# A change to a kernel

A Trainium2 kernel in raw Bass. Each change is traced through the code before it is run; then its result is given, and at the end why.

## The inputs

From the reference program:

~~~python
kernel_name = 'mk_macaron_d1_jaxref_r4_7463c1'
~~~

The reference program's inputs, by name, type and shape:

~~~text
L0_attn_x: float32 [4, 1024, 256]
L0_attn_Wq: float32 [256, 256]
L0_attn_bq: float32 [256]
L0_attn_Wk: float32 [256, 256]
L0_attn_bk: float32 [256]
L0_attn_Wv: float32 [256, 256]
L0_attn_bv: float32 [256]
L0_attn_Wo: float32 [256, 256]
L0_attn_bo: float32 [256]
L0_attn_J_attn: float32 [16, 16, 16]
L0_attn_lambda_attn: float32 []
L0_ffn_Wg: float32 [256, 8]
L0_ffn_W_in: float32 [8, 256, 1024]
L0_ffn_W_out: float32 [8, 512, 256]
~~~

## The kernel

This version passes the check below. Parts that the changes do not touch are left out, as marked.

~~~python
from contextlib import ExitStack
import concourse.bass as bass
from concourse import mybir
F32 = mybir.dt.float32
F32R = mybir.dt.float32r
BF16 = mybir.dt.bfloat16
I32 = mybir.dt.int32
ALU = mybir.AluOpType
ACT = mybir.ActivationFunctionType
AX = mybir.AxisListType
P = 128
BATCH, SEQ, D = 4, 1024, 256
TOK = BATCH * SEQ
NT = TOK // P
KD = D // P
EXP, TOPK, FF = 8, 2, 512
CAP = 1280
ST = CAP // P
KF = FF // P
NK = TOPK * NT
SLOTS = EXP * ST
NOWHERE = 1 << 20
LN_EPS = 1e-5
CHUNKS = [(0, 512), (512, 512), (1024, 256)]
class Kit:
# ... lines 26 to 33 left out
    def part(self, eng):
        eng.sem_inc(self.step_sem("parted"), 1)
    def sb(self, name, shape, dt=F32, ctx=None):
        return (ctx or self.ctx).enter_context(self.nc.sbuf_tensor(name, shape, dt))
# ... lines 38 to 44 left out
        for sems in self.kept.values():
            for sem in sems:
                eng.sem_clear(sem)
    def sem(self, name):
        return self.ctx.enter_context(self.nc.semaphore(name))
    def sems(self, prefix, names):
        return [self.sem(f"{prefix}_{n}") for n in names.split()]
def chain(kit, eng, sem):
    def link(ins):
        kit.steps[sem] = kit.steps.get(sem, 0) + 1
        ins.then_inc(kit.step_sem(sem), 1)
        eng.wait_ge(kit.step_sem(sem), kit.steps[sem])
    return link
def loop_chain(kit, eng, sem, i, steps):
    start = kit.steps.get(sem, 0)
    def link(ins):
        link.done += 1
        ins.then_inc(kit.step_sem(sem), 1)
        eng.wait_ge(kit.step_sem(sem), i * steps + (start + link.done))
    link.done = 0
    return link
def loop_done(kit, sem, link, trips, steps):
    assert link.done == steps
    kit.steps[sem] = kit.steps.get(sem, 0) + trips * steps
# ... lines 69 to 72 left out
        "before_bf": kit.sb("before_bf", [P, P], BF16),
        "ones_bf": kit.sb("ones_bf", [P, P], BF16),
        "mask": kit.sb("mask", [P, QC]),
        "rank": kit.sb("rank", [P, EXP]),
        "rank_i": kit.sb("rank_i", [P, EXP], I32),
        "spots": kit.sb("spots", [P, P]),
        "spots_i": kit.sb("spots_i", [P, P], I32),
        "lane": kit.sb("lane", [P, 1]),
        "lane_i": kit.sb("lane_i", [P, 1], I32),
        "before_tile": kit.sb("before_tile", [NK, NK]),
        "wg": kit.sb("wg", [P, KD, EXP]),
        "x": kit.sb("x_res", [P, NT * D]),
        "stats": kit.sb("stats", [P, NT, 6]),
# ... lines 86 to 91 left out
HP = 32
PACK = 6 * HD
KT = SEQ // P
QC = 512
ZEROS = TOPK * TOK // (8 * P)
def tile_stats(nc, c, t):
# ... lines 98 to 128 stand in the diff
            nc.gpsimd.memset(c["blank"][:], 0.0).then_inc(blank_ready, 1)
            for name, v in (("ident", 0.0), ("before_bf", 1.0), ("ones_bf", 1.0),
                            ("mask", 0.0), ("before_tile", 1.0)):
                link(nc.gpsimd.memset(c[name][:], v))
            link(nc.gpsimd.affine_select(out=c["ident"][:], in_=c["ident"][:], compare_op=ALU.not_equal, fill=1.0,
# ... lines 134 to 138 left out
            link(nc.gpsimd.iota(rank_i[:], pattern=[[-1, EXP]], base=EXP, channel_multiplier=0))
            link(nc.gpsimd.tensor_copy(c["rank"][:], rank_i[:]))
            link(nc.gpsimd.affine_select(out=c["before_tile"][:], in_=c["before_tile"][:], compare_op=ALU.is_ge, fill=0.0,
                                         base=-1, pattern=[[1, NK]], channel_multiplier=-1))
            link(nc.gpsimd.iota(c["spots_i"][:], pattern=[[1, P]], base=0, channel_multiplier=0))
# ... lines 144 to 150 stand in the diff
    link(nc.vector.tensor_scalar(mean, mean, 0.5, None, ALU.mult))
    link(nc.vector.tensor_tensor(a, me, mo, ALU.subtract))
    link(nc.vector.tensor_tensor(a, a, a, ALU.mult))
# ... lines 154 to 160 stand in the diff
    link(nc.vector.tensor_scalar(b, b, -0.5, 1.5, ALU.mult, ALU.add))
    link(nc.vector.tensor_tensor(rstd, a, b, ALU.mult))
NIN, NOUT = KD * 2 * FF, KF * D
W_PARTS = [(z * NIN // 2, (z + 1) * NIN // 2) for z in range(2)] + [(NIN, NIN + NOUT)]
def expert_weights(kit, ctx, r):
    sb = lambda n, dt=F32: kit.sb(f"e{r}_{n}", [P, NIN + NOUT], dt, ctx)
    whole = lambda n: kit.sb(f"e{r}_{n}", [P, SLOTS], I32, ctx)
# ... lines 168 to 189 stand in the diff
        mean, rstd = sb("mean", [P, NT]), sb("rstd", [P, NT])
        tmp = [sb(f"tmp{i}", [P, NT]) for i in range(3)]
# ... lines 192 to 205 stand in the diff
        tp = [ps(f"tp{u}", [P, 512]) for u in range(R)]
# ... lines 207 to 213 stand in the diff
            "tiles_added ranked numbered is_made lane_made within_made column_made piece_read listed list_ready rows_out w_loaded w_split w_rest")
        with nc.Block() as block:
            @block.sync
            def _(sp):
                load_weights(nc.sync, held, w_in_dram, w_out_dram, 0, w_loaded)
                for q in range(NT // 4):
                    sp.wait_ge(normed, (q + 1) * 4)
                    sp.dma_start(xn_dram.rearrange("(t p) d -> p t d", p=P)[:, q * 4:(q + 1) * 4, :],
                                 xn[:, q * 4 * D:(q + 1) * 4 * D].rearrange("p (t d) -> p t d", d=D)).then_inc(rows_out, 16)
                sp.wait_ge(c["zeroed"], 16 * ZEROS)
            @block.gpsimd
            def _(pool):
# ... lines 226 to 244 stand in the diff
                    nc.vector.tensor_tensor(prob[:], lg[i], wide(den[:]), ALU.subtract).then_inc(centred, 1)
                    dve.wait_ge(powered, i + 1)
                    link(nc.vector.reduce_sum(den[:], prob[:], AX.X))
                    link(nc.vector.reciprocal(den[:], den[:]))
# ... lines 249 to 299 stand in the diff
                link(nc.vector.tensor_scalar(second[:], tile, float(NT + 1), -float(TOK), ALU.is_ge, ALU.mult))
                link(nc.vector.tensor_scalar(row[:], tile, float(P), -float(P), ALU.mult, ALU.add))
                link(nc.vector.tensor_tensor(row[:], row[:], lane, ALU.add))
# ... lines 303 to 319 stand in the diff
                        act.wait_ge(logits_done, t - R + 1)
                    nc.scalar.copy(xnT[t % R][:].rearrange("p k q -> p (k q)"), tp[t % R][:, 0:D]).then_inc(xnT_ready, 1)
# ... lines 322 to 327 stand in the diff
                for t in range(U + AHEAD, U + AHEAD + R):
                    turn(t)
                act.wait_ge(w_loaded, 32)
# ... lines 331 to 342 stand in the diff
                    pe.wait_ge(normed, t + 1)
                    if t >= R:
                        pe.wait_ge(xnT_ready, t - R + 1)
                    for k in range(KD):
                        last = nc.tensor.transpose(tp[t % R][:, k * P:(k + 1) * P], xn[:, t * D + k * P:t * D + (k + 1) * P], c["ident"][:])
                    last.then_inc(tposed, 1)
                def project(t):
                    pe.wait_ge(xnT_ready, t + 1)
# ... lines 351 to 382 stand in the diff
        ps = lambda n, s: kit.ps(f"e{r}_{n}", s, ctx)
        w_raw, w_hi, w_lo = held["raw"], held["hi"], held["lo"]
        slots, slots_in, y_row = held["slots"], held["slots_in"], held["y_row"]
        s_hi, s_lo = sb("s_hi", [P, KD, CAP], F32R), sb("s_lo", [P, KD, CAP], F32R)
# ... lines 387 to 390 left out
        res = [sb(f"res{u}", [P, D]) for u in range(4)]
        tp = ps("tp", [P, KD, 512])
        a_ps = [ps(f"a{u}", [P, 512]) for u in range(2)]
        g_ps = [ps(f"g{u}", [P, 512]) for u in range(2)]
        o_ps = [ps(f"o{u}", [P, 512]) for u in range(2)]
        (w_loaded, w_split, w_rest, s_tposed, s_hi_done, s_lo_done, a_done, g_done, gelu_done, hid_done,
# ... lines 397 to 403 stand in the diff
        HID0, O0, RES0, Y0 = 2, 2 * ST, 2, 16
        RB = len(res)
        sent_in = lambda q, n: len([m for m in range(n) if m % RB == q])
        BODY = 2 * ST
# ... lines 408 to 416 left out
        with nc.Block() as block:
            @block.sync
            def _(sp):
                sp.sem_inc(w_rest, NW)
                for e in range(1, EXP):
                    sp.wait_ge(w_rest, e * NW)
                    load_weights(nc.sync, held, w_in_dram, w_out_dram, e, w_loaded)
# ... lines 424 to 434 stand in the diff
                        pool.wait_ge(res_ready, e * ST + j + 1 + RES0)
                        kit.part(pool)
                        b = e % 2 * ST + j
                        at = e * ST + j
                        nc.gpsimd.indirect_dma_start(ydram, bass.IndirectOffsetOnAxis(ap=y_row[:, at:at + 1], axis=0), res[b % RB][:], None,
                                                     bounds_check=last_row, oob_is_err=False).then_inc(y_sent[b % RB], 16)
                for e in range(EXP):
# ... lines 442 to 449 stand in the diff
                    pool.wait_ge(y_sent[q], Y0 + EXP // 2 * SENT)
            @block.vector
            def _(dve):
                dve.sem_inc(o_done, O0)
                def slots_lo(e, ci):
                    c0, n = CHUNKS[ci]
                    dve.wait_ge(s_hi_done, e * NC + ci + 1)
                    nc.vector.tensor_tensor(s_lo[:, :, c0:c0 + n], tp[:, :, 0:n],
                                            s_hi[:, :, c0:c0 + n].bitcast(F32), ALU.subtract).then_inc(s_lo_done, 1)
                def body(i, u, more):
                    e = i * 2 + u
                    def hidden(ci):
                        n = CHUNKS[ci][1]
                        h = (u * NC + ci) % 2
                        c0 = CHUNKS[ci - 2][0] + CHUNKS[ci - 2][1] - (0 if ci >= 2 else CAP)
                        dve.wait_ge(o_done, e * ST + c0 // P + O0)
                        for f in range(KF):
# ... lines 467 to 471 left out
                            nc.vector.tensor_tensor(hid[q][:, 0:n], act_a[q][:, 0:n], g_ps[q][:, 0:n],
                                                    ALU.mult).then_inc(hid_done, 1)
# ... lines 474 to 476 left out
                            nc.vector.tensor_tensor(h_lo[h][:, f, 0:n], hid[q][:, 0:n],
                                                    h_hi[h][:, f, 0:n].bitcast(F32), ALU.subtract).then_inc(h_lo_done, 1)
                    def weights_rest(z):
                        a, b = W_PARTS[z]
                        dve.wait_ge(w_split, e * NW + z + 1)
                        nc.vector.tensor_tensor(w_lo[1 - u][:, a:b], w_raw[:, a:b], w_hi[1 - u][:, a:b].bitcast(F32),
                                                ALU.subtract).then_inc(w_rest, 1)
# ... lines 484 to 499 left out
            def _(act):
                act.sem_inc(hid_done, HID0)
                act.sem_inc(h_lo_done, HID0)
                def slots_hi(e, ci):
                    c0, n = CHUNKS[ci]
                    act.wait_ge(s_tposed, e * NC + ci + 1)
                    nc.scalar.copy(s_hi[:, :, c0:c0 + n], tp[:, :, 0:n]).then_inc(s_hi_done, 1)
                def body(i, u, more):
# ... lines 508 to 516 left out
                    def results(ci):
                        c0, n = CHUNKS[ci]
                        for j in range(c0 // P, (c0 + n) // P):
# ... lines 520 to 522 left out
                            act.wait_ge(y_sent[b % RB], Y0 + SENT * i + b // RB * 16)
                            nc.scalar.copy(res[b % RB][:], o_ps[(u * ST + j) % 2][:, 0:D]).then_inc(res_ready, 1)
                    def weights_high(z):
                        a, b = W_PARTS[z]
                        if z == 0:
                            act.wait_ge(w_loaded, (e + 1) * 32)
                            act.wait_ge(o_done, e * ST + O0)
                        nc.scalar.copy(w_hi[1 - u][:, a:b], w_raw[:, a:b]).then_inc(w_split, 1)
# ... lines 531 to 549 left out
                in_turn(nc.scalar, body)
            @block.tensor
            def _(pe):
                pe.sem_inc(s_lo_done, 1)
# ... lines 554 to 561 stand in the diff
                            at = (c0 // P + j) * D + k * P
                            last = nc.tensor.transpose(tp[:, k, j * P:(j + 1) * P], slots[u][:, at:at + P], c["ident"][:])
                    last.then_inc(s_tposed, 1)
                def body(i, u, more):
                    e = i * 2 + u
                    def up(ci):
                        c0, n = CHUNKS[ci]
                        pe.wait_ge(s_lo_done, e * NC + ci + 2)
                        if ci == 0:
                            pe.wait_ge(w_rest, (e + 1) * NW)
                        for f in range(KF):
# ... lines 573 to 575 left out
                            for half, bank, done in ((0, a_ps, a_done), (KF, g_ps, g_done)):
                                terms = [(w, s, k) for k in range(KD)
                                         for w, s in ((w_hi[u], s_hi), (w_hi[u], s_lo), (w_lo[u], s_hi))]
                                for z, (w, s, k) in enumerate(terms):
                                    last = nc.tensor.matmul(bank[q][:, 0:n], w_in_at(w, k, half + f),
                                                            s[:, k, c0:c0 + n], start=(z == 0),
                                                            stop=(z == len(terms) - 1))
                                last.then_inc(done, 1)
                    def down(ci):
                        c0, n = CHUNKS[ci]
                        h = (u * NC + ci) % 2
                        pe.wait_ge(h_lo_done, e * NC * KF + (ci + 1) * KF + HID0)
                        for j in range(n // P):
# ... lines 589 to 592 left out
                            for z, (w, s, k) in enumerate(terms):
                                last = nc.tensor.matmul(o_ps[(u * ST + c0 // P + j) % 2][:, 0:D],
# ... lines 595 to 612 left out
def combine(kit, c, r, ydram, gates, out_dram, proj=None):
    nc, x = kit.nc, c["x"]
    U, NB = 4, 4
    with ExitStack() as ctx:
        y = [kit.sb(f"c{r}_y{u}", [P, TOPK, U, D], F32, ctx) for u in range(NB)]
        scaled, first, mixed, stored, stats_done = kit.sems_again("combine", "scaled first mixed stored stats_done")
        y_in = kit.sems_again("combine_y_in", "0 1 2 3")
        gate = lambda k, t: gates[:].rearrange("p k t -> p (k t)")[:, bass.ds(t + k * NT, 1)]
        with nc.Block() as block:
            @block.sync
            def _(sp):
# ... lines 624 to 647 left out
            def _(pool):
                with nc.gpsimd.Fori(0, NT // U // NB) as i:
                    for u in range(NB):
                        s = i * NB + u
                        pool.wait_ge(scaled, (s + 1) * U)
                        kit.part(pool)
                        xs = x[:, bass.ds(s * (U * D), U * D)]
                        nc.gpsimd.tensor_tensor(xs, xs, y[u][:, 0, :, :].rearrange("p t d -> p (t d)"), ALU.add).then_inc(first, 1)
            @block.vector
            def _(dve):
# ... lines 658 to 674 left out
                    nc.vector.tensor_tensor(proj["lo"][:], proj["raw"][:], proj["hi"][:].bitcast(F32), ALU.subtract).then_inc(proj["split"], 1)
                    nc.vector.tensor_scalar(proj["bias"][:, 2, :], proj["bias"][:, 0, :], 0.25, None, ALU.mult).then_inc(proj["split"], 1)
            @block.scalar
            def _(act):
                with nc.scalar.Fori(0, NT // U // NB) as i:
                    for u in range(NB):
                        s = i * NB + u
                        act.wait_ge(y_in[u], (i + 1) * 16 * TOPK)
                        for v in range(U):
                            nc.scalar.activation(y[u][:, 0, v, :], y[u][:, 0, v, :], ACT.Copy, scale=gate(0, s * U + v)).then_inc(scaled, 1)
                if proj is not None:
                    act.wait_ge(proj["in"], proj["loads"] * 16)
                    nc.scalar.copy(proj["hi"][:], proj["raw"][:]).then_inc(proj["split"], 1)
PROJ_W = 3 * KD * D
def projections(kit, ctx, w):
    sb = lambda n, s, dt=F32: kit.sb(f"q_{n}", s, dt, ctx)
    proj = {"w": w, "raw": sb("w_raw", [P, PROJ_W + KD * P]), "loads": 3 + 2 * KD + 2 + 1,
            "hi": sb("w_hi", [P, PROJ_W + KD * P], F32R), "lo": sb("w_lo", [P, PROJ_W + KD * P], F32R),
# ... lines 693 to 711 left out
    for t, to, at, n in ((qp, 0, 0, 4 * HD), (qp, 4 * HD, 0, 2 * HD), (kp, 0, 4 * HD, 2 * HD), (kp, 2 * HD, 4 * HD, 4 * HD)):
# ... lines 713 to 722 left out
    U = QC // P
    with ExitStack() as ctx:
        sb = lambda n, s, dt=F32: kit.sb(f"q_{n}", s, dt, ctx)
        ps = lambda n, s: kit.ps(f"q_{n}", s, ctx)
        mean, rstd = sb("mean", [P, NT]), sb("rstd", [P, NT])
        tmp = [sb(f"tmp{i}", [P, NT]) for i in range(3)]
# ... lines 729 to 789 left out
            def _(pool):
                nc.gpsimd.memset(vals[:], 0.0).then_inc(v_ready, 1)
                pool.wait_ge(v_ready, 1)
                nc.gpsimd.memset(vals[:, :, :, HD:HD + 1], 1.0).then_inc(v_ready, 1)
                with nc.gpsimd.Fori(0, 2 * BATCH) as i:
                    for g in range(KD):
                        for n, (name, hi, lo) in enumerate((("q", Q_HI, Q_LO), ("k", K_HI, K_LO), ("tk", TK_HI, TK_LO))):
                            pool.wait_ge(hi_done, i * 10 + g * 5 + (1, 3, 4)[n])
                            nc.gpsimd.tensor_tensor(pack[g][:, lo, :], full[name][g][:], pack[g][:, hi, :].bitcast(F32),
                                                    ALU.subtract).then_inc(pool_lo, 1)
# ... lines 800 to 937 left out
EARLY = (BATCH - 1) * HEADS * 2
def of_heads(o_dram):
    return o_dram.rearrange("g (j r) (a c) -> (g j) r a c", j=GH, a=2)
def attend(kit, c, packs, v_dram, o_dram, inv_dram, bo_dram, group, group_in):
    nc, x = kit.nc, c["x"]
    GROUPS = BATCH * NG
    NB = 3
# ... lines 945 to 952 left out
    UNITS = [(0, 0), (3, 0), (1, 0), (4, 0), (2, 0), (5, 0), (4, 1), (6, 0), (5, 1), (7, 0), (6, 1), (7, 1)]
    NU = len(UNITS)
    with ExitStack() as ctx:
        sb = lambda n, s, dt=F32: kit.sb(f"a_{n}", s, dt, ctx)
        ps = lambda n, s: kit.ps(f"a_{n}", s, ctx)
        tiles = [group] + [group_tiles(kit, ctx, u) for u in range(1, NB)]
# ... lines 959 to 966 left out
        sums = sb("sums", [EARLY, QC])
        s_ps = [ps(f"s{u}", [P, 2 * QC]) for u in range(2)]
        NM = 3
# ... lines 970 to 982 left out
        TURNS = {7: (0, 0), 13: (0, 1), 19: (0, 2), 1: (-1, 3)}
# ... lines 984 to 1014 left out
        with nc.Block() as block:
# ... lines 1016 to 1143 left out
            def _(pe):
# ... lines 1145 to 1191 left out
                def body(i, u, left):
                    g = i * NB + u
                    for s in range(NS):
                        for j in range(GH):
# ... lines 1196 to 1204 left out
                            if s:
                                blocks = STEPS[s - 1][1]
                                when = {1: (3,), 2: (1, 3), 3: (2, 3)}[len(blocks)]
                                part = {j_: blocks[n:n + 1] if n + 1 < len(when) else blocks[n:] for n, j_ in enumerate(when)}.get(j)
# ... lines 1209 to 1227 left out
def project_out(kit, c, o_dram, inv_dram, wo_dram):
    nc, x = kit.nc, c["x"]
    U = QC // P
    with ExitStack() as ctx:
        wo = kit.sb("p_wo", [P, KD, D], F32, ctx)
        sums = kit.sb("p_sums", [P, QC], F32, ctx)
        o, inv, mean = ([kit.sb(f"p_{n}{u}", [P, KD, QC], F32, ctx) for u in range(2)] for n in ("o", "inv", "mean"))
        NY = U
        y_ps = [kit.ps(f"p_y{u}", [P, QC], ctx) for u in range(NY)]
        wo_in, sums_in, inverted, inv_out, averaged, y_done, y_read, stats_done = kit.sems(
# ... lines 1238 to 1241 left out
        with nc.Block() as block:
            @block.sync
            def _(sp):
# ... lines 1245 to 1266 left out
            def _(dve):
                dve.wait_ge(sums_in, 16)
                nc.vector.reciprocal(sums[EARLY:, :], sums[EARLY:, :]).then_inc(inverted, 1)
                with nc.vector.Fori(0, BATCH) as b:
                    def add(half):
                        for u in range(U):
                            t = (b * 2 + half) * U + u
                            dve.wait_ge(y_done, 2 * U + t + 1)
                            xt = x[:, bass.ds(t * D, D)]
                            nc.vector.tensor_tensor(xt, y_ps[u % NY][:, 0:D], xt, ALU.add).then_inc(y_read, 1)
                        for u in range(U):
                            t = (b * 2 + half) * U + u
                            dve.wait_ge(y_read, NY + t + 1)
                            tile_stats(nc, c, t).then_inc(stats_done, 1)
                    add(0)
                    add(1)
                dve.wait_ge(stats_done, NT)
            @block.gpsimd
            def _(pool):
                pool.sem_inc(y_done, 2 * U)
                with nc.gpsimd.Fori(0, BATCH) as b:
                    for half in range(2):
                        pool.wait_ge(o_in[half], (b + 1) * NL * 16)
                        kit.part(pool)
                        pool.wait_ge(y_done, (b * 2 + half + 1) * U)
                        nc.gpsimd.tensor_tensor(mean[half][:], o[half][:], inv[half][:], ALU.mult).then_inc(averaged, 1)
            @block.tensor
            def _(pe):
                pe.wait_ge(wo_in, 16)
                pe.sem_inc(y_read, NY)
                with nc.tensor.Fori(0, BATCH) as b:
                    for half in range(2):
                        i = b * 2 + half
                        pe.wait_ge(averaged, i + 1 + 2)
                        for u in range(U):
                            t = i * U + u
                            pe.wait_ge(y_read, t + 1)
                            for k in range(KD):
                                last = nc.tensor.matmul(y_ps[u % NY][:, 0:D], mean[half][:, k, u * P:(u + 1) * P], wo[:, k, :],
                                                        start=(k == 0), stop=(k == KD - 1))
                            last.then_inc(y_done, 1)
def program(nc, x, w, out):
    with ExitStack() as ctx:
        kit = Kit(nc, ctx)
        c = constants(kit)
# ... lines 1312 to 1319 stand in the diff
        inv_dram = scratch("inverse_sums", (P, QC))
# ... lines 1321 to 1328 stand in the diff
            mixture(0)
        with ExitStack() as attention:
            group = group_tiles(kit, attention, 0)
            group_in = kit.sem("a_loaded_0")
# ... lines 1333 to 1366 left out
~~~

## The check

Each version is built for the chip and then run in the instruction-level simulator with its race detector on. The run must end, and the outputs must be finite and agree with the reference within bounds. A version can fail by a data race, a semaphore race, a deadlock, NaN or inf, wrong values, a read of memory that it has not written, or a refusal by the build. The simulator fills memory that was never written with NaN and refuses most reads of bytes that still belong to an earlier tile. The race detector takes semaphore waits and drains, with what follows from them, as order. Queue order serves between TensorE's matmuls and transposes, except in the row-tile case below; on another engine it does not order a compute instruction's write after an earlier compute instruction's read, whatever the distance. It also counts as data races, when nothing orders them, two engines on one PSUM bank and 32-partition quadrant, reads included; two matmuls from different row tiles of one tiling mode into one bank and quadrant; and two Pool instructions in which different Q7 cores both read or both write the same 16 partitions, the cores being counted from each operand's start partition. A wait on an engine's compute instruction covers its earlier compute instructions. Most reads of SBUF or PSUM bytes last written under another tensor's name are refused, padding included.

## Change 1, to the kernel above

~~~diff
--- before.py
+++ after.py
@@ -98,31 +98,23 @@
     return nc.vector.bn_stats(c["stats"][:].rearrange("p t s -> p (t s)")[:, bass.ds(t * 6, 6)], c["x"][:, bass.ds(t * D, D)])
 def build_constants(kit, c, x_dram, wg_dram, ydram):
     nc = kit.nc
-    stats_done, wg_in, blank_ready = kit.sems("const", "stats_done wg_in blank_ready")
+    wg_in, blank_ready = kit.sems("const", "wg_in blank_ready")
     c["zeroed"] = kit.sem("zeroed")
-    x_in = kit.sems("const_x_in", "0 1 2 3")
+    c["x_in"] = kit.sems("const_x_in", "0 1 2 3")
     rank_i = c["rank_i"]
     with nc.Block() as block:
         @block.sync
         def _(sp):
             xv = x_dram.rearrange("(t p) d -> p t d", p=P)
+            sp.dma_start(c["wg"][:], wg_dram.rearrange("(k p) e -> p k e", p=P)).then_inc(wg_in, 16)
             for q in range(4):
                 n = NT // 4
                 sp.dma_start(c["x"][:, q * n * D:(q + 1) * n * D].rearrange("p (t d) -> p t d", d=D),
-                             xv[:, q * n:(q + 1) * n, :]).then_inc(x_in[q], 16)
-            sp.dma_start(c["wg"][:], wg_dram.rearrange("(k p) e -> p k e", p=P)).then_inc(wg_in, 16)
+                             xv[:, q * n:(q + 1) * n, :]).then_inc(c["x_in"][q], 16)
             sp.wait_ge(blank_ready, 1)
             for q in range(ZEROS):
                 sp.dma_start(ydram[q * 8 * P:(q + 1) * 8 * P, :].rearrange("(p j) c -> p (j c)", p=P), c["blank"][:]).then_inc(c["zeroed"], 16)
             sp.wait_ge(wg_in, 16)
-        @block.vector
-        def _(dve):
-            for q in range(4):
-                dve.wait_ge(x_in[q], 16)
-                with nc.vector.Fori(0, NT // 4 // 4) as i:
-                    for u in range(4):
-                        tile_stats(nc, c, i * 4 + (q * NT // 4 + u)).then_inc(stats_done, 1)
-            dve.wait_ge(stats_done, NT)
         @block.gpsimd
         def _(pool):
             link = chain(kit, pool, "pool_step")
@@ -144,7 +136,7 @@
             link(nc.gpsimd.tensor_copy(c["spots"][:], c["spots_i"][:]))
             link(nc.gpsimd.iota(c["lane_i"][:], pattern=[[0, 1]], base=0, channel_multiplier=1))
             link(nc.gpsimd.tensor_copy(c["lane"][:], c["lane_i"][:]))
-def rstd_of(nc, link, mean, rstd, stats, tmp, root_ready, act_ready):
+def rstd_of(nc, link, mean, rstd, stats, tmp, root_ready, act_ready, turn=1):
     me, qe, mo, qo = stats[:, :, 1], stats[:, :, 2], stats[:, :, 4], stats[:, :, 5]
     a, b, ve = tmp
     link(nc.vector.tensor_tensor(mean, me, mo, ALU.add))
@@ -154,7 +146,7 @@
     link(nc.vector.tensor_tensor(b, qe, qo, ALU.add))
     link(nc.vector.tensor_scalar(b, b, 1.0 / D, LN_EPS, ALU.mult, ALU.add))
     nc.vector.scalar_tensor_tensor(ve, a, 0.25, b, ALU.mult, ALU.add).then_inc(root_ready, 1)
-    nc.vector.wait_ge(act_ready, 1)
+    nc.vector.wait_ge(act_ready, turn)
     link(nc.vector.reciprocal(a, rstd))
     link(nc.vector.tensor_tensor(b, a, a, ALU.mult))
     link(nc.vector.tensor_tensor(b, b, ve, ALU.mult))
@@ -168,22 +160,28 @@
     return {"raw": sb("w_raw"), "hi": [sb(f"w_hi{u}", F32R) for u in range(2)], "lo": [sb(f"w_lo{u}", F32R) for u in range(2)],
             "token": whole("token"), "y_row": whole("y_row"),
             "slots": [kit.sb(f"e{r}_slots{u}", [P, ST * D], F32, ctx) for u in range(2)],
-            "slots_in": kit.sems(f"e{r}_slots_in", "0 1")}
-def gather_slots(pool, held, xn_dram, e, j):
-    at = e * ST + j
-    pool.indirect_dma_start(held["slots"][e % 2][:, j * D:(j + 1) * D], None, xn_dram,
-                            bass.IndirectOffsetOnAxis(ap=held["token"][:, at:at + 1], axis=0)).then_inc(held["slots_in"][e % 2], 16)
+            "y_sent": kit.sems(f"e{r}_y_sent", "0 1 2 3"),
+            "slots_in": [kit.sems(f"e{r}_slots_in{u}", "0 1") for u in range(2)]}
+def gather_slots(pool, held, xn_dram, e):
+    slots_in = held["slots_in"][e % 2]
+    for j in range(ST):
+        if j >= 2:
+            pool.wait_ge(slots_in[j % 2], (e // 2 * (ST // 2) + j // 2) * 16)
+        at = e * ST + j
+        pool.indirect_dma_start(held["slots"][e % 2][:, j * D:(j + 1) * D], None, xn_dram,
+                                bass.IndirectOffsetOnAxis(ap=held["token"][:, at:at + 1], axis=0)).then_inc(slots_in[j % 2], 16)
 def load_weights(eng, weights, w_in_dram, w_out_dram, e, sem):
     eng.dma_start(weights["raw"][:, 0:NIN].rearrange("p (k f) -> p k f", k=KD),
                   w_in_dram.rearrange("e (k p) f -> p (e k) f", p=P)[:, bass.ds(e * KD, KD), :]).then_inc(sem, 16)
     eng.dma_start(weights["raw"][:, NIN:].rearrange("p (k d) -> p k d", k=KF),
                   w_out_dram.rearrange("e (k p) d -> p (e k) d", p=P)[:, bass.ds(e * KF, KF), :]).then_inc(sem, 16)
-def route(kit, c, r, w_in_dram, w_out_dram, xn_dram, gates, held):
+def route(kit, c, r, w_in_dram, w_out_dram, xn_dram, spare, gates, held):
     nc, x, wg = kit.nc, c["x"], c["wg"]
     CH, R, AHEAD = 2, 4, 2
     U = NT // CH
     PIECES = 4
     N = NK // PIECES
+    HALVES = [slice(0, U), slice(U, NT)] if r == 0 else [slice(0, NT)]
     with ExitStack() as ctx:
         sb = lambda n, s, dt=F32: kit.sb(f"r{r}_{n}", s, dt, ctx)
         ps = lambda n, s: kit.ps(f"r{r}_{n}", s, ctx)
@@ -192,14 +190,14 @@
         xn = sb("xn", [P, NT * D])
         xnT = [sb(f"xnT{u}", [P, KD, P]) for u in range(R)]
         prob, pick = sb("prob", [P, U, EXP]), sb("pick", [P, U, EXP])
-        hot, spot = (sb(n, [P, TOPK, NT, EXP]) for n in ("hot", "spot"))
-        hot_bf = sb("hot_bf", [P, TOPK, NT, EXP], BF16)
+        hot, spot = (sb(n, [P, NK, EXP]) for n in ("hot", "spot"))
+        hot_bf = sb("hot_bf", [P, NK, EXP], BF16)
         earlier = sb("earlier", [NK, NK, EXP], BF16)
-        best, rk, slot, keep, column, within = (sb(n, [P, TOPK, NT]) for n in ("best", "rk", "slot", "keep", "column", "within"))
+        best, rk, slot, keep, column, within = (sb(n, [P, NK]) for n in ("best", "rk", "slot", "keep", "column", "within"))
         slot_i, tile_i, within_i, number_i = (sb(n, [P, NK], I32) for n in ("slot_i", "tile_i", "within_i", "number_i"))
         number = sb("number", [P, NK])
         den, sums = sb("den", [P, U]), sb("sums", [P, NT])
-        is_within = sb("is_within", [P, NK, P], BF16)
+        is_within = [sb(f"is_within{u}", [P, N, P], BF16) for u in range(2)]
         is_column = [sb(f"is_column{u}", [P, N, SLOTS], BF16) for u in range(2)]
         valued = [sb(f"valued{u}", [P, N, 2 * SLOTS], BF16) for u in range(2)]
         row, none, second = sb("row", [P, SLOTS]), sb("none", [P, SLOTS]), sb("second", [P, SLOTS])
@@ -207,7 +205,12 @@
         lg_ps = [ps(f"lg{i}", [P, 512]) for i in range(CH)]
         rank_ps, list_ps = ps("rank", [P, 512]), ps("list", [P, 512])
         lg = [a[:, 0:U * EXP].rearrange("p (t e) -> p t e", e=EXP) for a in lg_ps]
-        listed_ps, per_tile = list_ps[:, 0:2 * SLOTS], list_ps[0:NK, 2 * SLOTS:2 * SLOTS + EXP]
+        listed_ps = list_ps[:, 0:2 * SLOTS]
+        per_tile = [list_ps[0:U, 256:256 + EXP], lg_ps[1][0:NK, 256:256 + EXP]]
+        PLACED = [slice(0, U), slice(U, NK)]
+        rank_of = [lg_ps[0][:, 384:384 + U * EXP], rank_ps[:, 0:(NK - U) * EXP]]
+        assert U == N
+        stats_done = kit.sem(f"r{r}_stats_done")
         (root_ready, root_done, normed, tposed, xnT_ready, logits_done, centred, powered, hot_ready, tiles_counted,
          tiles_added, ranked, numbered, is_made, lane_made, within_made, column_made, piece_read, listed, list_ready, rows_out, w_loaded, w_split, w_rest) = kit.sems_again(
             "route", "root_ready root_done normed tposed xnT_ready logits_done centred powered hot_ready tiles_counted "
@@ -226,19 +229,29 @@
                 link = chain(kit, pool, "pool_step")
                 link(nc.gpsimd.iota(number_i[:], pattern=[[1, NK]], base=1, channel_multiplier=0))
                 nc.gpsimd.tensor_copy(number[:], number_i[:]).then_inc(numbered, 1)
+                pool.wait_ge(numbered, 1)
+                for q, sent in enumerate(held["y_sent"]):
+                    nc.gpsimd.dma_start(spare[q], number[:, 0:16]).then_inc(sent, 16)
                 pool.wait_ge(rows_out, 16 * (NT // 4))
                 pool.wait_ge(list_ready, 2)
-                for j in range(ST):
-                    gather_slots(nc.gpsimd, held, xn_dram, 0, j)
+                gather_slots(nc.gpsimd, held, xn_dram, 0)
             @block.vector
             def _(dve):
                 link = chain(kit, dve, "dve_step")
-                rstd_of(nc, link, mean[:], rstd[:], c["stats"], [a[:] for a in tmp], root_ready, root_done)
-                for t in range(NT):
-                    nc.vector.tensor_scalar(xn[:, t * D:(t + 1) * D], x[:, t * D:(t + 1) * D], mean[:, t:t + 1],
-                                            rstd[:, t:t + 1], ALU.subtract, ALU.mult).then_inc(normed, 1)
+                def normalize(tiles, part):
+                    rstd_of(nc, link, mean[:, tiles], rstd[:, tiles], c["stats"][:, tiles, :], [a[:, tiles] for a in tmp],
+                            root_ready, root_done, part + 1)
+                    for t in range(NT)[tiles]:
+                        nc.vector.tensor_scalar(xn[:, t * D:(t + 1) * D], x[:, t * D:(t + 1) * D], mean[:, t:t + 1],
+                                                rstd[:, t:t + 1], ALU.subtract, ALU.mult).then_inc(normed, 1)
+                for part, tiles in enumerate(HALVES):
+                    if r == 0:
+                        for t in range(NT)[tiles]:
+                            dve.wait_ge(c["x_in"][t // (NT // 4)], 16)
+                            tile_stats(nc, c, t).then_inc(stats_done, 1)
+                        dve.wait_ge(stats_done, tiles.stop)
+                    normalize(tiles, part)
                 def choose(i):
-                    tiles = slice(i * U, (i + 1) * U)
                     wide = lambda a: a.unsqueeze(2).to_broadcast([P, U, EXP])
                     dve.wait_ge(logits_done, (i + 1) * U)
                     link(nc.vector.reduce_max(den[:], lg[i], AX.X))
@@ -249,51 +262,56 @@
                     link(nc.vector.tensor_tensor(prob[:], prob[:], wide(den[:]), ALU.mult))
                     rank = c["rank"][:].unsqueeze(1).to_broadcast([P, U, EXP])
                     for k in range(TOPK):
-                        link(nc.vector.reduce_max(best[:, k, tiles], prob[:], AX.X))
-                        link(nc.vector.tensor_tensor(pick[:], prob[:], wide(best[:, k, tiles]), ALU.is_ge))
+                        kts = slice(k * NT + i * U, k * NT + (i + 1) * U)
+                        link(nc.vector.reduce_max(best[:, kts], prob[:], AX.X))
+                        link(nc.vector.tensor_tensor(pick[:], prob[:], wide(best[:, kts]), ALU.is_ge))
                         link(nc.vector.tensor_tensor(pick[:], pick[:], rank, ALU.mult))
-                        link(nc.vector.reduce_max(rk[:, k, tiles], pick[:], AX.X))
-                        link(nc.vector.tensor_tensor(hot[:, k, tiles, :], rank, wide(rk[:, k, tiles]), ALU.is_equal))
+                        link(nc.vector.reduce_max(rk[:, kts], pick[:], AX.X))
+                        link(nc.vector.tensor_tensor(hot[:, kts, :], rank, wide(rk[:, kts]), ALU.is_equal))
+                        nc.vector.tensor_copy(hot_bf[:, kts, :], hot[:, kts, :]).then_inc(hot_ready, 1)
                         if k == 0:
-                            link(nc.vector.scalar_tensor_tensor(prob[:], hot[:, 0, tiles, :], -2.0, prob[:], ALU.mult, ALU.add))
-                    nc.vector.tensor_copy(hot_bf[:, :, tiles, :], hot[:, :, tiles, :]).then_inc(hot_ready, 1)
-                choose(0)
-                dve.wait_ge(w_split, 1)
-                nc.vector.tensor_tensor(held["lo"][0][:], held["raw"][:], held["hi"][0][:].bitcast(F32),
-                                        ALU.subtract).then_inc(w_rest, 1)
-                choose(1)
-                flat = lambda a: a[:].rearrange("p k t -> p (k t)")
-                dve.wait_ge(tiles_counted, 1)
-                nc.vector.tensor_tensor(earlier[:], c["before_tile"][:].unsqueeze(2).to_broadcast([NK, NK, EXP]),
-                                        per_tile.unsqueeze(1).to_broadcast([NK, NK, EXP]), ALU.mult).then_inc(tiles_added, 1)
-                dve.wait_ge(ranked, 1)
-                ranks = rank_ps[:].rearrange("p (k t e) -> p k t e", k=TOPK, e=EXP)
-                link(nc.vector.tensor_tensor(spot[:], ranks, hot[:], ALU.mult))
-                link(nc.vector.reduce_sum(slot[:], spot[:], AX.X))
-                link(nc.vector.tensor_copy(slot_i[:], flat(slot)))
-                link(nc.vector.tensor_scalar(within_i[:], slot_i[:], P - 1, None, ALU.bitwise_and))
-                link(nc.vector.tensor_copy(flat(within), within_i[:]))
-                link(nc.vector.tensor_scalar(tile_i[:], slot_i[:], 7, None, ALU.arith_shift_right))
-                link(nc.vector.tensor_copy(flat(column), tile_i[:]))
-                link(nc.vector.scalar_tensor_tensor(column[:], rk[:], -float(ST), column[:], ALU.mult, ALU.add))
-                link(nc.vector.tensor_scalar(keep[:], slot[:], float(CAP), None, ALU.is_lt))
-                link(nc.vector.tensor_scalar(column[:], column[:], float(EXP * ST + SLOTS), None, ALU.add))
-                link(nc.vector.tensor_tensor(column[:], column[:], keep[:], ALU.mult))
-                link(nc.vector.tensor_scalar(column[:], column[:], -float(SLOTS), None, ALU.add))
-                dve.wait_ge(numbered, 1)
-                for z in range(PIECES):
+                            link(nc.vector.scalar_tensor_tensor(prob[:], hot[:, kts, :], -2.0, prob[:], ALU.mult, ALU.add))
+                def place(i):
+                    kts, tiles = PLACED[i], PLACED[i].stop
+                    n = kts.stop - kts.start
+                    dve.wait_ge(tiles_counted, i + 1)
+                    nc.vector.tensor_tensor(earlier[0:tiles, kts, :], c["before_tile"][0:tiles, kts].unsqueeze(2).to_broadcast([tiles, n, EXP]),
+                                            per_tile[i].unsqueeze(1).to_broadcast([tiles, n, EXP]), ALU.mult).then_inc(tiles_added, 1)
+                    dve.wait_ge(ranked, i + 1)
+                    dve.wait_ge(hot_ready, (1, CH * TOPK)[i])
+                    link(nc.vector.tensor_tensor(spot[:, kts, :], rank_of[i].rearrange("p (a e) -> p a e", e=EXP), hot[:, kts, :], ALU.mult))
+                    link(nc.vector.reduce_sum(slot[:, kts], spot[:, kts, :], AX.X))
+                    link(nc.vector.tensor_copy(slot_i[:, kts], slot[:, kts]))
+                    link(nc.vector.tensor_scalar(within_i[:, kts], slot_i[:, kts], P - 1, None, ALU.bitwise_and))
+                    link(nc.vector.tensor_copy(within[:, kts], within_i[:, kts]))
+                    link(nc.vector.tensor_scalar(tile_i[:, kts], slot_i[:, kts], 7, None, ALU.arith_shift_right))
+                    link(nc.vector.tensor_copy(column[:, kts], tile_i[:, kts]))
+                    link(nc.vector.scalar_tensor_tensor(column[:, kts], rk[:, kts], -float(ST), column[:, kts], ALU.mult, ALU.add))
+                    link(nc.vector.tensor_scalar(keep[:, kts], slot[:, kts], float(CAP), None, ALU.is_lt))
+                    link(nc.vector.tensor_scalar(column[:, kts], column[:, kts], float(EXP * ST + SLOTS), None, ALU.add))
+                    link(nc.vector.tensor_tensor(column[:, kts], column[:, kts], keep[:, kts], ALU.mult))
+                    link(nc.vector.tensor_scalar(column[:, kts], column[:, kts], -float(SLOTS), None, ALU.add))
+                def one_hots(z):
                     kts = slice(z * N, (z + 1) * N)
                     if z >= 2:
                         dve.wait_ge(lane_made, z - 1)
                     nc.vector.tensor_tensor(is_column[z % 2][:], c["spots"][:, 0:SLOTS].unsqueeze(1).to_broadcast([P, N, SLOTS]),
-                                            flat(column)[:, kts].unsqueeze(2).to_broadcast([P, N, SLOTS]), ALU.is_equal).then_inc(is_made, 1)
-                    nc.vector.tensor_tensor(is_within[:, kts, :], c["spots"][:].unsqueeze(1).to_broadcast([P, N, P]),
-                                            flat(within)[:, kts].unsqueeze(2).to_broadcast([P, N, P]), ALU.is_equal).then_inc(within_made, 1)
-                    dve.wait_ge(is_made, z + 1)
+                                            column[:, kts].unsqueeze(2).to_broadcast([P, N, SLOTS]), ALU.is_equal).then_inc(is_made, 1)
                     if z >= 2:
                         dve.wait_ge(piece_read, z - 1)
+                    nc.vector.tensor_tensor(is_within[z % 2][:], c["spots"][:].unsqueeze(1).to_broadcast([P, N, P]),
+                                            within[:, kts].unsqueeze(2).to_broadcast([P, N, P]), ALU.is_equal).then_inc(within_made, 1)
+                    dve.wait_ge(is_made, z + 1)
                     nc.vector.tensor_tensor(valued[z % 2][:, :, SLOTS:], is_column[z % 2][:],
                                             number[:, kts].unsqueeze(2).to_broadcast([P, N, SLOTS]), ALU.mult).then_inc(column_made, 1)
+                choose(0)
+                place(0)
+                dve.wait_ge(numbered, 1)
+                one_hots(0)
+                choose(1)
+                place(1)
+                for z in range(1, PIECES):
+                    one_hots(z)
                 dve.wait_ge(listed, 1)
                 lane, tile = listed_ps[:, 0:SLOTS], listed_ps[:, SLOTS:]
                 link(nc.vector.tensor_scalar(none[:], tile, 0.0, float(NOWHERE), ALU.is_equal, ALU.mult))
@@ -303,17 +321,21 @@
                 link(nc.vector.tensor_tensor(second[:], second[:], row[:], ALU.add))
                 nc.vector.tensor_scalar(held["token"][:], second[:], 0.0, None, ALU.max).then_inc(list_ready, 1)
                 nc.vector.tensor_tensor(held["y_row"][:], row[:], none[:], ALU.add).then_inc(list_ready, 1)
+                dve.wait_ge(w_split, 1)
+                nc.vector.tensor_tensor(held["lo"][0][:], held["raw"][:], held["hi"][0][:].bitcast(F32),
+                                        ALU.subtract).then_inc(w_rest, 1)
                 link(nc.vector.tensor_tensor(best[:], best[:], keep[:], ALU.mult))
-                link(nc.vector.tensor_tensor(sums[:], best[:, 0, :], best[:, 1, :], ALU.add))
+                link(nc.vector.tensor_tensor(sums[:], best[:, 0:NT], best[:, NT:], ALU.add))
                 link(nc.vector.tensor_scalar(sums[:], sums[:], 1e-9, None, ALU.max))
                 link(nc.vector.reciprocal(sums[:], sums[:]))
                 link(nc.vector.tensor_scalar(sums[:], sums[:], 0.5, None, ALU.mult))
                 for k in range(TOPK):
-                    link(nc.vector.tensor_tensor(gates[:, k, :], best[:, k, :], sums[:], ALU.mult))
+                    link(nc.vector.tensor_tensor(gates[:, k, :], best[:, k * NT:(k + 1) * NT], sums[:], ALU.mult))
             @block.scalar
             def _(act):
-                act.wait_ge(root_ready, 1)
-                nc.scalar.activation(rstd[:], tmp[2][:], ACT.Sqrt).then_inc(root_done, 1)
+                for part, tiles in enumerate(HALVES):
+                    act.wait_ge(root_ready, part + 1)
+                    nc.scalar.activation(rstd[:, tiles], tmp[2][:, tiles], ACT.Sqrt).then_inc(root_done, 1)
                 def turn(t):
                     act.wait_ge(tposed, t + 1)
                     if t >= R:
@@ -322,6 +344,11 @@
                 def exponentials(i):
                     act.wait_ge(centred, i + 1)
                     nc.scalar.activation(prob[:], prob[:], ACT.Exp).then_inc(powered, 1)
+                def by_lane(z):
+                    act.wait_ge(is_made, z + 1)
+                    if z >= 2:
+                        act.wait_ge(piece_read, z - 1)
+                    nc.scalar.activation(valued[z % 2][:, :, 0:SLOTS], is_column[z % 2][:], ACT.Copy, scale=c["lane"][:, 0:1]).then_inc(lane_made, 1)
                 for t in range(U + AHEAD):
                     turn(t)
                 exponentials(0)
@@ -331,12 +358,10 @@
                 nc.scalar.copy(held["hi"][0][:], held["raw"][:]).then_inc(w_split, 1)
                 for t in range(U + AHEAD + R, NT):
                     turn(t)
+                by_lane(0)
                 exponentials(1)
-                for z in range(PIECES):
-                    act.wait_ge(is_made, z + 1)
-                    if z >= 2:
-                        act.wait_ge(piece_read, z - 1)
-                    nc.scalar.activation(valued[z % 2][:, :, 0:SLOTS], is_column[z % 2][:], ACT.Copy, scale=c["lane"][:, 0:1]).then_inc(lane_made, 1)
+                for z in range(1, PIECES):
+                    by_lane(z)
             @block.tensor
             def _(pe):
                 def transposes(t):
@@ -351,32 +376,43 @@
                     for k in range(KD):
                         last = nc.tensor.matmul(lg[t // U][:, t % U, :], xnT[t % R][:, k, :], wg[:, k, :], start=(k == 0), stop=(k == KD - 1))
                     last.then_inc(logits_done, 1)
+                def count(i):
+                    pe.wait_ge(hot_ready, (1, CH * TOPK)[i])
+                    for e in range(EXP):
+                        last = nc.tensor.matmul(per_tile[i][:, e:e + 1], hot_bf[:, 0:PLACED[i].stop, e], c["ones_bf"][:, 0:1], start=True, stop=True)
+                    last.then_inc(tiles_counted, 1)
+                    nc.tensor.matmul(rank_of[i], c["before_bf"][:], hot_bf[:, PLACED[i], :].rearrange("p a e -> p (a e)"), start=True, stop=False)
+                def rank(i):
+                    tiles = PLACED[i].stop
+                    pe.wait_ge(tiles_added, i + 1)
+                    nc.tensor.matmul(rank_of[i], c["ones_bf"][0:tiles, :], earlier[0:tiles, PLACED[i], :].rearrange("p a e -> p (a e)"),
+                                     start=False, stop=True).then_inc(ranked, 1)
+                def enlist(z):
+                    pe.wait_ge(within_made, z + 1)
+                    pe.wait_ge(column_made, z + 1)
+                    pe.wait_ge(lane_made, z + 1)
+                    for v in range(N):
+                        last = nc.tensor.matmul(listed_ps, is_within[z % 2][:, v, :], valued[z % 2][:, v, :],
+                                                start=(z == 0 and v == 0), stop=(z == PIECES - 1 and v == N - 1))
+                    last.then_inc(piece_read, 1)
                 for t in range(AHEAD):
                     transposes(t)
                 for t in range(NT):
                     if t + AHEAD < NT:
                         transposes(t + AHEAD)
                     project(t)
-                pe.wait_ge(hot_ready, CH)
-                hot_of = hot_bf[:].rearrange("p k t e -> p (k t) e")
-                for e in range(EXP):
-                    last = nc.tensor.matmul(per_tile[:, e:e + 1], hot_of[:, :, e], c["ones_bf"][:, 0:1], start=True, stop=True)
-                last.then_inc(tiles_counted, 1)
-                nc.tensor.matmul(rank_ps[:], c["before_bf"][:], hot_bf[:].rearrange("p k t e -> p (k t e)"), start=True, stop=False)
-                pe.wait_ge(tiles_added, 1)
-                nc.tensor.matmul(rank_ps[:], c["ones_bf"][0:NK, :], earlier[:].rearrange("p a e -> p (a e)"),
-                                 start=False, stop=True).then_inc(ranked, 1)
-                for kt in range(NK):
-                    if kt % N == 0:
-                        pe.wait_ge(within_made, kt // N + 1)
-                        pe.wait_ge(column_made, kt // N + 1)
-                        pe.wait_ge(lane_made, kt // N + 1)
-                    last = nc.tensor.matmul(listed_ps, is_within[:, kt, :], valued[kt // N % 2][:, kt % N, :], start=(kt == 0), stop=(kt == NK - 1))
-                    if kt % N == N - 1:
-                        last.then_inc(piece_read, 1)
+                    if t == U + 5:
+                        count(0)
+                    if t == U + 8:
+                        rank(0)
+                enlist(0)
+                count(1)
+                rank(1)
+                for z in range(1, PIECES):
+                    enlist(z)
                 pe.wait_ge(piece_read, PIECES)
                 pe.sem_inc(listed, 1)
-def experts(kit, c, r, w_in_dram, w_out_dram, xn_dram, ydram, spare, held):
+def experts(kit, c, r, w_in_dram, w_out_dram, xn_dram, ydram, held):
     nc = kit.nc
     with ExitStack() as ctx:
         sb = lambda n, s, dt=F32: kit.sb(f"e{r}_{n}", s, dt, ctx)
@@ -397,7 +433,7 @@
          h_hi_done, h_lo_done, o_done, res_ready) = kit.sems_again(
             "experts", "w_loaded w_split w_rest s_tposed s_hi_done s_lo_done a_done g_done gelu_done hid_done "
             "h_hi_done h_lo_done o_done res_ready")
-        y_sent = kit.sems(f"e{r}_y_sent", "0 1 2 3")
+        y_sent = held["y_sent"]
         NC, NW = len(CHUNKS), len(W_PARTS)
         w_in_at = lambda w, k, f: w[:, k * 2 * FF + f * P:k * 2 * FF + (f + 1) * P]
         w_out_at = lambda w, k: w[:, NIN + k * D:NIN + (k + 1) * D]
@@ -424,11 +460,6 @@
             @block.gpsimd
             def _(pool):
                 last_row = nc.gpsimd.to_reg(TOPK * TOK - 1)
-                link = chain(kit, pool, "pool_step")
-                for q in range(RB):
-                    link(nc.gpsimd.memset(res[q][:], 0.0))
-                for q in range(RB):
-                    nc.gpsimd.dma_start(spare[q], res[q][:, 0:16]).then_inc(y_sent[q], Y0)
                 def send(e, ci):
                     c0, n = CHUNKS[ci]
                     for j in range(c0 // P, (c0 + n) // P):
@@ -442,8 +473,7 @@
                     if e + 1 < EXP:
                         if e:
                             pool.wait_ge(s_tposed, e * NC)
-                        for j in range(ST):
-                            gather_slots(nc.gpsimd, held, xn_dram, e + 1, j)
+                        gather_slots(nc.gpsimd, held, xn_dram, e + 1)
                     for ci in range(NC):
                         send(e, ci)
                 for q in range(RB):
@@ -554,8 +584,8 @@
                 pe.sem_inc(res_ready, RES0)
                 def transposes(e, u, tile, ci):
                     c0, n = CHUNKS[ci]
-                    if ci == 0:
-                        pe.wait_ge(slots_in[u], (tile + 1) * 16 * ST)
+                    for landed in slots_in[u]:
+                        pe.wait_ge(landed, tile * (ST // 2 * 16) + (c0 + n) // P // 2 * 16)
                     pe.wait_ge(s_lo_done, e * NC + ci + 1)
                     for j in range(n // P):
                         for k in range(KD):
@@ -1312,8 +1342,8 @@
         gates = kit.sb("gates", [P, TOPK, NT])
         scratch = lambda name, shape: nc.dram_tensor(name, shape, F32, kind="Internal").ap()
         xn_dram = scratch("normalized", (TOK, D))
+        spare = scratch("spare", (4, P, 16))
         ydram = scratch("choice_rows", (TOPK * TOK, D))
-        spare = scratch("spare", (4, P, 16))
         packs = scratch("packs", (BATCH * NG, 8, GH * HD, SEQ))
         v_dram = scratch("values", (BATCH * NG, KT, P, GH * HP))
         o_dram = scratch("attended", (BATCH * NG, P, SEQ))
@@ -1321,8 +1351,8 @@
         def mixture(r):
             with ExitStack() as both:
                 held = expert_weights(kit, both, r)
-                route(kit, c, r, w["W_in"], w["W_out"], xn_dram, gates, held)
-                experts(kit, c, r, w["W_in"], w["W_out"], xn_dram, ydram, spare, held)
+                route(kit, c, r, w["W_in"], w["W_out"], xn_dram, spare, gates, held)
+                experts(kit, c, r, w["W_in"], w["W_out"], xn_dram, ydram, held)
         with ExitStack() as first:
             c["blank"] = kit.sb("blank", [P, 8 * D], F32, first)
             build_constants(kit, c, x, w["Wg"], ydram)
~~~

### Trace

**Step 1, the hunks.**
- Constants: `stats_done` and its vector block go; `wg` loads first; `x_in` moves to `c["x_in"]`.
- `rstd_of` gains `turn`.
- `expert_weights`: `y_sent` is allocated here; `slots_in` becomes two semaphores per slot buffer; `gather_slots` loops j with waits.
- `route` buffers: flat [P, NK] shapes, `is_within` in two 16-wide buffers, `per_tile` in `list_ps` and `lg_ps[1]`, `rank_of` in `lg_ps[0]` and `rank_ps`.
- Pool in `route`: four DMAs `number[:, 0:16]` to `spare[q]`, each adding 16 to `y_sent[q]`.
- Vector: statistics in halves for r=0, `place(0)` and `one_hots(0)` ahead of `choose(1)`; `lo` is made later.
- Scalar: two square roots, `by_lane(0)` before `exponentials(1)`.
- Tensor: `count`, `rank`, `enlist`.
- `experts`: the memsets of `res` and their spare DMAs go; the transposes wait per chunk.

**Step 2, statistics.** With NT=32, `c["x_in"][t // 8]` guards each tile, and `stats_done` reaches 16, then 32, matching `tiles.stop`. These waits replace the removed block's waits. `root_ready`/`root_done` run 1, 2 with `turn` 1, 2. ScalarE takes both roots before any turn; VectorE's second half needs no turn, so no cycle arises. For r=1 there is one slice, with statistics from the combine stage.

**Step 3, PSUM layout.** U=16, NK=64, EXP=8. `lg` uses columns 0:128 of each bank, `rank_of[0]` columns 384:512 of `lg_ps[0]`, `per_tile[1]` 256:264 of `lg_ps[1]`, and `rank_of[1]` 384 columns. Banks: 4+2+1+1 = 8.
Does PE write `lg_ps[0]` while VectorE reads its logits? `count(0)` waits `hot_ready` 1, set after the linked logit reads of `choose(0)`. `count(1)` waits 4 = CH·TOPK, after `choose(1)`'s reads of `lg_ps[1]`. Between `count(0)` at t=21 and `rank(0)` at t=24, projections go to `lg_ps[1]`, so no start flag clears the open group in `lg_ps[0]`. The Trainium skill's PSUM page makes that clearing per bank and quadrant; the closing `start=False` therefore adds.
`place(0)` reads `per_tile[0]` before `within_made` 1, on which `enlist(0)` waits before writing `list_ps`.

**Step 4, values.** PLACED[0] is the first choice of tiles 0..15, exactly the first `hot_bf` copy; 16:64 needs all 64 counts, and `per_tile[1]` has them. `earlier[0:16, 0:16]` and `earlier[0:64, 16:64]` are disjoint, so the second write cannot overtake a read of the first. Ranks keep the old order.

**Step 5, deadlock.** PE at t=21 has issued transposes through 23. ScalarE runs turns 0..17, `exponentials(0)`, then turns 18..21, so `project(21)` is fed and `hot_ready` 1 can come. Turns 22..31 need only PE and the weights. `rank(0)` precedes `by_lane(0)`'s need of `is_made` 1; `enlist(0)` needs `one_hots(0)`, which precedes `choose(1)`. No cycle.

**Step 6, double buffers.** For z=2, `is_column[0]` is rewritten after `lane_made` 1 (ScalarE's read). VectorE's own read at z=0 is covered because z=1 waits `is_made` 2, a later instruction. `is_within[0]` and `valued[0]` wait `piece_read` 1; at z=3 the same waits ask 2. ScalarE's half of `valued` also waits `piece_read`.

**Step 7, gathers.** ST=10, five per semaphore per tile. j=2 waits 16, j=9 waits 64. PE waits 32, 64, 80 for chunks ending at 512, 1024, 1280, plus 80 per tile. Only one DMA per semaphore is in flight, so the partial counts are unambiguous. A reuse of the slot buffer still follows `s_tposed`.

**Step 8, the moved spare DMA.** `nc.gpsimd.dma_start(spare[q], number[:, 0:16]).then_inc(sent, 16)`. The source is written and waited on (`numbered` 1), and `y_sent` still gets 16 = Y0. But `number` belongs to `route`'s ExitStack. Who waits before its bytes are reused? In `route`, Pool waits `rows_out`, `list_ready` and `slots_in`; nobody waits `y_sent`. The first waiter is ScalarE in `results`, in `experts`: `act.wait_ge(y_sent[b % RB], Y0 + ...)`. The old source `res` was protected by exactly that wait.

Overlay, if stacked allocation reuses the space: `number` lies after 640 + 32768 + 4096 + 1024 + 4096 + 1024 + 1024 + 1536 + 1024 = 47232 bytes of `route`. In `experts`, `s_hi` and `s_lo` fill 20480; the hidden buffers (declarations left out; two each of `h_hi`, `h_lo` at 4·512·4 = 8192 bytes) take 32768 more. Byte 47232 thus falls among them whichever order they take, well before `res` if `res` follows as printed. Those are written ahead of the results depending on them: `hidden(0)` waits only `o_done` at its seed O0, and `results(0)` follows from it. ScalarE's `y_sent` wait does not order them if the overlaid chunk is the first; for the second, the printed order is incomplete.

**Step 9, can another wait cover it?** Pool waits for later gathers on its queue inside `route`. The Trainium skill's DMA page says a later descriptor's completion on one engine shows earlier ones have finished reading, and SWDGE posts from all 16 engines; yet it names the completion semaphore as the author's order. The detector takes semaphore waits and drains. Whether it credits queue order to earlier DMAs, or whether the block's end drains them, is not printed.

**Step 10, weighing.** The tensor, scalar and vector rearrangement closes. One hole remains: four DMA reads of `number` outlive its allocation without their own wait, and `experts` writes over those bytes. The forecast is a data race in SBUF, with a fair chance that the later gather waits count as order and the version passes.

Verdict before the run: it fails with a data race (chance of passing: 48 in 100).

### Result

The version passed the check.

## Why change 1 passed

A near version failed with a semaphore race:

~~~text
SemaphoreRace: Pool (I-154) waits for semaphore $108 e0_slots_in0_0 >= 16, which can be met by Pool (I-148) (incremented it to 16) and also by Pool (I-151) (incremented it to 32): on hardware the wait may pass after either.
~~~

From that version to this one (the hunks that bear on the fault; 6 others are left out):

~~~diff
--- before.py
+++ after.py
@@ -161,18 +161,14 @@
             "token": whole("token"), "y_row": whole("y_row"),
             "slots": [kit.sb(f"e{r}_slots{u}", [P, ST * D], F32, ctx) for u in range(2)],
-            "slots_in": [kit.sems(f"e{r}_slots_in{u}", "0 1 2") for u in range(2)]}
-def chunk_of(j):
-    return [ci for ci, (c0, n) in enumerate(CHUNKS) if c0 <= j * P < c0 + n][0]
+            "y_sent": kit.sems(f"e{r}_y_sent", "0 1 2 3"),
+            "slots_in": [kit.sems(f"e{r}_slots_in{u}", "0 1") for u in range(2)]}
 def gather_slots(pool, held, xn_dram, e):
-    IN_FLIGHT = 2
-    tiles = lambda ci: CHUNKS[ci][1] // P
+    slots_in = held["slots_in"][e % 2]
     for j in range(ST):
-        if j >= IN_FLIGHT:
-            ci = chunk_of(j - IN_FLIGHT)
-            pool.wait_ge(held["slots_in"][e % 2][ci], (e // 2 * tiles(ci) + j - IN_FLIGHT - CHUNKS[ci][0] // P + 1) * 16)
+        if j >= 2:
+            pool.wait_ge(slots_in[j % 2], (e // 2 * (ST // 2) + j // 2) * 16)
         at = e * ST + j
         pool.indirect_dma_start(held["slots"][e % 2][:, j * D:(j + 1) * D], None, xn_dram,
-                                bass.IndirectOffsetOnAxis(ap=held["token"][:, at:at + 1], axis=0)).then_inc(
-                                    held["slots_in"][e % 2][chunk_of(j)], 16)
+                                bass.IndirectOffsetOnAxis(ap=held["token"][:, at:at + 1], axis=0)).then_inc(slots_in[j % 2], 16)
 def load_weights(eng, weights, w_in_dram, w_out_dram, e, sem):
     eng.dma_start(weights["raw"][:, 0:NIN].rearrange("p (k f) -> p k f", k=KD),
@@ -588,5 +585,6 @@
                 def transposes(e, u, tile, ci):
                     c0, n = CHUNKS[ci]
-                    pe.wait_ge(slots_in[u][ci], (tile + 1) * 16 * (n // P))
+                    for landed in slots_in[u]:
+                        pe.wait_ge(landed, tile * (ST // 2 * 16) + (c0 + n) // P // 2 * 16)
                     pe.wait_ge(s_lo_done, e * NC + ci + 1)
                     for j in range(n // P):
~~~

The easiest place to break was the gathers' shared semaphores. In `gather_slots`, gather j goes to `slots_in[j % 2]`, and from j=2 on `pool.wait_ge(slots_in[j % 2], (e // 2 * (ST // 2) + j // 2) * 16)` requires every earlier gather on that semaphore to have landed. For e=0, j=2 waits for 16, which only j=0 can supply; j=4 waits for 32. Between tiles, `pool.wait_ge(s_tposed, e * NC)` follows PE waits that reach 80 on both semaphores. PE's counts are 32, 64 and 80 per tile; the gather that would raise 32 to 48 is not issued before 32 is seen.

The near version put j=0 and j=1 both on `slots_in[0]` (chunk 0), and j=2 waited for 16 there. Either gather could meet it. The message says exactly that of `e0_slots_in0_0`; I-148 and I-151 are likely those gathers, I-154 the wait.

The rule comes from the message, and the DMA page agrees: two in-flight DMAs sharing a semaphore make intermediate counts ambiguous. In the near version PE still waited for a chunk's full count, so chip damage from it is not run and not evident. The pass settles nothing about the chip.

The trace in hindsight. Step 8 went wrong, and step 9 left its doubt open. "nobody waits `y_sent`" in `route` is true, but it was assumed that only a wait on that semaphore protects `number`. Step 9 then says that credit for queue order "is not printed". That is so: the check's "A wait on an engine's compute instruction covers its earlier compute instructions." speaks of compute instructions, not of DMAs.

The spare DMAs precede the gathers on Pool, whose `pool.wait_ge(slots_in[j % 2], ...)` waits pass before `route` ends. `experts` repeats the order: `transposes` waits on both `slots_in`, and `slots_hi` waits on `s_tposed` before writing `s_hi`. The DMA page supports it too: SWDGE posts from all 16 engines, and a later completion shows that earlier descriptors on that engine and queue finished reading.

Step 8's "`hidden(0)` waits only `o_done`" claims more than the printed lines show, and the printed inputs pass through `up`, behind those gather waits. Step 7's gather counts are right, though "only one DMA per semaphore" needed the `s_tposed` wait for the next tile's first two gathers.

Step 2's "statistics from the combine stage" is not borne out either: `project_out` adds to `x` and calls `tile_stats` again on every tile, so a `mixture(1)` that follows it reads those statistics. The order of the calls is left out of the print, and the verdict does not rest on it.

To carry over. When DMAs are limited in flight, check that each increment an intermediate count leaves out is ordered after the wait or after the increments that it counted. When a DMA's source buffer is released, look for waits on later DMAs of the same Pool queue before calling its read unordered.
